# A change to a kernel

A Trainium2 kernel in raw Bass. Each change is traced through the code before it is run; then its result is given, and at the end why.

## The inputs

From the reference program:

~~~python
kernel_name = 'mk_vit_tower_d1_tok_img768_r4_f00210'
~~~

The reference program's inputs, by name, type and shape:

~~~text
x: float32 [16, 3, 64, 64]
L0_tok_W0: float32 [64, 48]
L0_tok_b0: float32 [64]
L0_tok_W1: float32 [64, 192]
L0_tok_b1: float32 [64]
L0_tok_W2: float32 [64, 768]
L0_tok_b2: float32 [64]
L0_tok_Wf: float32 [192, 192]
L0_tok_bf: float32 [192]
L0_tok_idx0: int32 [4096]
L0_tok_idx1: int32 [1024]
L0_tok_idx2: int32 [256]
L0_attn_W_attn: float32 [192, 576]
L0_attn_b_attn: float32 [576]
L0_attn_W_proj: float32 [192, 192]
L0_attn_b_proj: float32 [192]
L0_ffn_weights_in: float32 [21, 192]
L0_ffn_weights_out: float32 [21, 192]
~~~

## The kernel

This version passes the check below. Parts that the changes do not touch are left out, as marked.

~~~python
import concourse.bass as bass
from concourse import mybir
from contextlib import ExitStack
B, CH, IMG = 16, 3, 64
GP, EMB = 16, 64
D = 3 * EMB
S = IMG * IMG // GP
P = 128
TT = S // P
NT = B * TT
H, HS = 12, 16
HALF = D // 2
# ... lines 13 to 22 left out
PARTS = 3
KQ = 6 * HS
KM = KQ + 2
# ... lines 26 to 32 stand in the diff
class Image:
    def __init__(self, pair, off):
        self.pair, self.off = pair, off
        number = off if isinstance(pair, int) else None
        self.first, self.second, self.late, self.last = number == 0, number == 1, number == B - 2, number == B - 1
    def __add__(self, n):
        return Image(self.pair, self.off + n)
    def __sub__(self, n):
        return Image(self.pair, self.off - n)
    def count(self, per, more=0):
        return self.pair * (2 * per) + (self.off * per + more)
def vit_tower_kernel(nc, x0, x1, x2, ix0, ix1, ix2, w0, w1t, w2t, wft, bcol, bf,
# ... lines 45 to 51 left out
    with ctx:
        def sb(name, shape, dt=fp32):
            return ctx.enter_context(nc.sbuf_tensor(name, shape, dt))
        def sem(name):
            return ctx.enter_context(nc.semaphore(name))
# ... lines 57 to 90 left out
        PART = [sb(f"PART{i}", [HALF, 4, S], bf16) for i in range(PARTS)]
        RES = sb("RES", [HALF, 4, S])
        QS = [sb(f"QS{i}", [KM, H, S], bf16) for i in range(RING)]
        KS = [sb(f"KS{i}", [KM, H, S], bf16) for i in range(RING)]
# ... lines 95 to 97 left out
        MT = sb("MT", [2 * HG, G, S], bf16)
# ... lines 99 to 121 left out
        PT = sb("PT", [P, SU, 512])
# ... lines 123 to 137 left out
        ld_first = sem("ld_first")
        g2r_ok = sem("g2r_ok")
        ht_ps, ht_ok = sem("ht_ps"), sem("ht_ok")
        ld_idx, ld_const, ld_interp, ld_z2 = sem("ld_idx"), sem("ld_const"), sem("ld_interp"), sem("ld_z2")
        g2_in, g1_in = sem("g2_in"), sem("g1_in")
        g1r_ok, g0r_ok = sem("g1r_ok"), sem("g0r_ok")
        g0_in = [sem(f"g0_in{t}") for t in range(TT)]
        pe_a, pe_d = sem("pe_a"), sem("pe_d")
        act_a, dve_d = sem("act_a"), sem("dve_d")
        va_init = sem("va_init")
        stat, var_ok, sd_ok, rstd_ok, nmr_ok = sem("stat"), sem("var_ok"), sem("sd_ok"), sem("rstd_ok"), sem("nmr_ok")
        xn_ok, xt_ps, xnt_ok, qk_ps, p0_ok, r_ok, p1_ok, p2_ok = [
            sem(n) for n in ("xn_ok", "xt_ps", "xnt_ok", "qk_ps", "p0_ok", "r_ok", "p1_ok", "p2_ok")]
        stacked = [sem(f"stacked_{w}") for w in "qk"]
# ... lines 152 to 158 stand in the diff
            sem(n) for n in ("w6_ok", "x2p_ok", "lgt_ok", "lt_ps", "ch_ok", "cr_ok", "cm_ok", "c6_ok")]
        st2_ok, mv2_ok = sem("st2_ok"), sem("mv2_ok")
        ld_ones = sem("ld_ones")
        bpv_ps, bpv_ok, hb_ok = sem("bpv_ps"), sem("bpv_ok"), sem("hb_ok")
        x2_ok, x2t_ps, x2t_ok, lg_ps, lg_ok, ge_ok, tree = [
            sem(n) for n in ("x2_ok", "x2t_ps", "x2t_ok", "lg_ps", "lg_ok", "ge_ok", "tree")]
        co_ok, cot_ps, cot_ok, o_ps, o_ok = [
            sem(n) for n in ("co_ok", "cot_ps", "cot_ok", "o_ps", "o_ok")]
        out_ok = sem("out_ok")
# ... lines 168 to 180 left out
        def _(sp):
            for t, src in ((I2, ix2), (I1, ix1), (I0, ix0)):
                sp.dma_start(t[:, :], src).then_inc(ld_idx, 16)
            sp.dma_start(ID[:, :], identf).then_inc(ld_first, 16)
            for h in range(2):
                sp.dma_start(W2S[h * F2:(h + 1) * F2, :, :],
                             w2t[h * GP // 2 * F2:(h + 1) * GP // 2 * F2, :].rearrange("(g f) e -> f g e", g=GP // 2)).then_inc(ld_first, 16)
            sp.dma_start(W1S[:, :, :], w1t.rearrange("(g f) e -> f g e", g=2)).then_inc(ld_first, 16)
            sp.dma_start(WFS[:, :, :], wft.rearrange("(l e) o -> e l o", l=3)).then_inc(ld_first, 16)
            sp.dma_start(W0S[:, :], w0).then_inc(ld_first, 16)
            sp.dma_start(BC[:, :], bcol).then_inc(ld_first, 16)
            for t, src in ((BFB, bf), (BP, bp)):
                sp.dma_start(t[:, :], src.rearrange("(a n) -> a n", a=1).broadcast_to([P, D])).then_inc(ld_const, 16)
            sp.dma_start(LH[GP * F0:P, :, :].rearrange("k (b t) n -> k b (t n)", b=B),
                         interp.rearrange("k (a n) -> k a n", a=1).broadcast_to([T2 + T1, B, S])).then_inc(ld_interp, 16)
            sp.dma_start(BVC[:, :], bvc).then_inc(ld_const, 16)
            sp.dma_start(BQK[:, :], bqk).then_inc(ld_const, 16)
            sp.dma_start(WQ[:, 0, :], wa[0:P, 0:2 * D]).then_inc(ld_const, 16)
            sp.dma_start(WQ[REST:P, 1, :], wa[P:D, 0:2 * D]).then_inc(ld_const, 16)
            for t, src, c in ((WV, wa, 2 * D), (WP, wp, 0)):
                sp.dma_start(t[:, 0, :], src[REST:D, c:c + D]).then_inc(ld_const, 16)
                sp.dma_start(t[0:REST, 1, :], src[0:REST, c:c + D]).then_inc(ld_const, 16)
            sp.dma_start(WIN[:, :, :], wint.rearrange("(k p) n -> p k n", k=2)).then_inc(ld_const, 16)
            sp.dma_start(WEX, wext).then_inc(ld_const, 16)
            sp.dma_start(SEL[:, :], sel).then_inc(ld_const, 16)
            sp.dma_start(IDB[:, :], identb).then_inc(ld_const, 16)
            sp.dma_start(MASKQ[:, :, :], maskq.rearrange("q (a k) -> q a k", a=1).broadcast_to([P, 4, P])).then_inc(ld_const, 16)
            for i in range(RING):
                sp.dma_start(KS[i][KQ:KM, :, :].rearrange("r h s -> r (h s)"), onesk).then_inc(ld_ones, 16)
            sp.wait_ge(act_a, 6)
# ... lines 211 to 247 stand in the diff
                             HT[:, QD * k:QD * (k + 1), :]).then_inc(out_ok, 16)
            sp.wait_ge(out_ok, 16 * NQ)
        @block.gpsimd
        def _(pool):
# ... lines 252 to 260 left out
            for i in range(VRING):
                pool.memset(VA[i][:, :, :, HS:32], 0.0).then_inc(va_init, 1)
            pool.wait_ge(va_init, VRING)
            for i in range(VRING):
                pool.memset(VA[i][:, :, :, HS:HS + 1], 1.0).then_inc(va_init, 1)
            pool.memset(CARRY[:, :], 0.0).then_inc(va_init, 1)
            pool.wait_ge(va_init, 2 * VRING + 1)
            def low(b, w):
                pool.wait_ge(p1_ok, b.count(2, w + 1))
                pool.tensor_tensor(PART[2][:, 2 * w:2 * w + 2, :], RES[:, 2 * w:2 * w + 2, :], PART[1][:, 2 * w:2 * w + 2, :],
                                   ALU.subtract).then_inc(p2_ok, 1)
            def biased(b):
                pool.wait_ge(xn_ok, b.count(1, 1))
                if b.first:
                    pool.wait_ge(bpv_ok, 1)
                hv = HT[:, TT * b.off:TT * (b.off + 1), :]
                pool.tensor_tensor(hv, hv, BPV[:, :].rearrange("p (a d) -> p a d", a=1).broadcast_to([P, TT, D]), ALU.add).then_inc(hb_ok, 1)
            def causal(b, g, own):
                n = 2 * g + own
                if not (b.first and n == 0):
                    pool.wait_ge(carried, b.count(6, n))
                pool.wait_ge(exp_ok, b.count(SU, 3 * g + 2 + own))
                pool.tensor_tensor(CARRY[:, 1:2], CARRY[:, 0:1], CARRY[:, 0:1], ALU.add).then_inc(carried, 1)
                for r in ([0, 1], [2])[own]:
                    n = 2 if r < 2 else 4
# ... lines 286 to 313 stand in the diff
                pool.wait_ge(nmr_ok, 4 if k < NQ - 1 else 5)
                if k >= XQ:
                    pool.wait_ge(x2t_ps, k - XQ + 1)
# ... lines 317 to 324 left out
        def _(act):
# ... lines 326 to 359 left out
            def front(b):
                act.wait_ge(xt_ps, b.count(1, 1))
                nc.scalar.copy(XNT[:, :, :], BANK[MB][:, :].rearrange("p (k s) -> p k s", k=2)).then_inc(xnt_ok, 1)
            def norm(b):
                act.wait_ge(nmr_ok, 2 if b.off < 2 else 3)
                if not b.first:
                    act.wait_ge(xt_ps, b.count(1))
                for t in range(TT):
                    k = TT * b.off + t
                    ins = nc.scalar.activation(XN[:, t, :], HT[:, k, :], ACT.Identity, bias=NMR[:, k:k + 1], scale=RSTD[:, k:k + 1])
                ins.then_inc(xn_ok, 1)
            def values(b):
                act.wait_ge(v_ps, b.count(1, 1))
                if b.first:
                    act.wait_ge(va_init, 2 * VRING)
                if b.off >= VRING:
                    act.wait_ge(av_ps, (b - VRING + 1).count(3))
                nc.scalar.copy(VA[b.off % VRING][:, :, :, 0:HS], BANK[MA][:, 0:2 * D].rearrange("p (t h d) -> p t h d", t=TT, h=H)).then_inc(v_ok, 1)
            def first_part(b, w):
                act.wait_ge(qk_ps, b.count(2, w + 1))
                if not b.first:
                    act.wait_ge(stacked[w], b.count(6 * 16))
                for m in range(2):
                    ins = nc.scalar.activation(PART[0][:, 2 * w + m, :], BANK[MB][0:HALF, m * S:(m + 1) * S],
                                               ACT.Identity, bias=BQK[:, 2 * w + m:2 * w + m + 1])
                ins.then_inc(p0_ok, 1)
            def middle(b, w):
                act.wait_ge(r_ok, b.count(2, w + 1))
                nc.scalar.copy(PART[1][:, 2 * w:2 * w + 2, :], RES[:, 2 * w:2 * w + 2, :]).then_inc(p1_ok, 1)
            def outputs_t(b):
                act.wait_ge(t2_ps, b.count(1, 1))
                nc.scalar.copy(ONT[:, :, :], BANK[MA][:, :].rearrange("p (k s) -> p k s", k=2)).then_inc(ont_ok, 1)
            def out_group(b, late):
                if not b.first and not late:
                    act.wait_ge(t1_ps, b.count(2))
                if late:
                    act.wait_ge(av_ps, b.count(3, 3))
                    nc.scalar.copy(OT[:, 2, :], BANK[O_BANK[1]][:, 0:S]).then_inc(ot_ok, 1)
                else:
                    act.wait_ge(av_ps, b.count(3, 2))
                    nc.scalar.copy(OT[:, 0:2, :], BANK[O_BANK[0]][:, :].rearrange("p (g s) -> p g s", g=2)).then_inc(ot_ok, 1)
            def exp(b, par, v):
                act.wait_ge(st_ps, b.count(SU, v + 1))
                if not b.first and v % 3 == 0:
                    act.wait_ge(av_ps, (b - 1).count(3, v // 3 + 1))
                nc.scalar.activation(PT[:, v, :], BANK[T_BANK[(SU * par + v) % 2]][:, :], ACT.Exp, scale=SCALE).then_inc(exp_ok, 1)
            def maxima(b, g):
# ... lines 407 to 441 stand in the diff
            for t in range(TT):
                patches_t(t, 0)
                patches_t(t, 1)
# ... lines 445 to 456 left out
            norm(Image(0, 0))
            front(Image(0, 0))
            tokens(1, 4)
            act.wait_ge(ld_const, 16 * N_CONST)
            first_part(Image(0, 0), 0)
            tokens(1, 5)
            tokens(1, 6)
            middle(Image(0, 0), 0)
            first_part(Image(0, 0), 1)
            tokens(1, 7)
            middle(Image(0, 0), 1)
            norm(Image(0, 1))
# ... lines 469 to 480 stand in the diff
            def tokens_t(k):
                act.wait_ge(x2t_ps, k + 1)
                if k >= 2:
# ... lines 484 to 508 left out
            exp(last, 1, 6)
# ... lines 510 to 539 left out
        def _(dve):
# ... lines 541 to 591 left out
            def row_max(b, par, u):
                dve.wait_ge(s_ps, b.count(SU, u + 1))
                if u % 3 == 0 and not b.first:
                    dve.wait_ge(mp_ok, (b - 1).count(G, u // 3 + 1))
                bank = BANK[S_BANK[(SU * par + u) % 2]]
                g, r = u // 3, u % 3
                if r == 0:
                    nc.vector.reduce_max(MX[:, 0, HG * g:HG * (g + 1)], bank[:, :].rearrange("p (h k) -> p h k", h=4), AX.X).then_inc(max_ok, 1)
                else:
                    nc.vector.reduce_max(MX[:, 1, HG * g + 2 * r - 2:HG * g + 2 * r], bank[:, :].rearrange("p (h k) -> p h k", h=2), AX.X).then_inc(max_ok, 1)
            def rest(b, w):
                dve.wait_ge(p0_ok, b.count(2, w + 1))
                if not b.first:
                    dve.wait_ge(p2_ok, (b - 1).count(2, w + 1))
                for m in range(2):
                    ins = nc.vector.scalar_tensor_tensor(RES[:, 2 * w + m, :], BANK[MB][0:HALF, m * S:(m + 1) * S],
                                                         BQK[:, 2 * w + m:2 * w + m + 1], PART[0][:, 2 * w + m, :], ALU.add, ALU.subtract)
                ins.then_inc(r_ok, 1)
            def normalise(b, t):
                dve.wait_ge(t1_ps, b.count(2, t + 1))
                o = BANK[T1_BANK[t]][:, 0:3 * P].rearrange("p (h c) -> p h c", h=H)
                nc.vector.reciprocal(RC[:, t, :], o[:, :, HS]).then_inc(rc_ok, 1)
                dve.wait_ge(rc_ok, b.count(2, t + 1))
                nc.vector.tensor_tensor(ON[:, t, :].rearrange("p (h c) -> p h c", h=H), o[:, :, 0:HS],
                                        RC[:, t, :].rearrange("p (h a) -> p h a", a=1).broadcast_to([P, H, HS]), ALU.mult).then_inc(on_ok, 1)
            def minus_max(b, g):
                dve.wait_ge(max_ok, b.count(SU, 3 * g + 3))
                if not b.first:
                    dve.wait_ge(mt_ps, (b - 1).count(G, g + 1))
                mx = MX[:, :, HG * g:HG * (g + 1)]
                nc.vector.tensor_scalar(MP[:, g, :, 0, :], mx, -1.0, None, ALU.mult).then_inc(mh_ok, 1)
                dve.wait_ge(mh_ok, b.count(G, g + 1))
                nc.vector.scalar_tensor_tensor(MP[:, g, :, 1, :], mx, -1.0, MP[:, g, :, 0, :], ALU.mult, ALU.subtract).then_inc(mp_ok, 1)
            def residual(b):
                dve.wait_ge(pj_ps, b.count(1, 1))
                dve.wait_ge(hb_ok, b.count(1, 1))
                hv = HT[:, TT * b.off:TT * (b.off + 1), :]
                nc.vector.tensor_tensor(hv, BANK[MA][:, 0:2 * D].rearrange("p (t d) -> p t d", t=2), hv, ALU.add).then_inc(h2_ok, 1)
            def residual_statistics(b):
                dve.wait_ge(h2_ok, b.count(1, 1))
                for t in range(TT):
                    nc.vector.bn_stats(ST2[:, t, :], HT[:, TT * b.off + t, :]).then_inc(st2_ok, 1)
# ... lines 634 to 646 stand in the diff
                minus_max(b, 1)
# ... lines 648 to 659 stand in the diff
                    residual_statistics(b - 2)
            patches(0)
            for q in range(B // 2):
# ... lines 663 to 672 left out
            rest(Image(0, 0), 0)
            statistics(1, 5)
            statistics(1, 6)
            rest(Image(0, 0), 1)
# ... lines 677 to 688 left out
            nc.vector.tensor_tensor(WPART[:, 2, :], WR, WPART[:, 1, :], ALU.subtract).then_inc(w6_ok, 1)
            dve.wait_ge(w6_ok, 4)
            nc.vector.tensor_scalar(W6[:, :], WPART[:, 0, :], SEL[:, 0:1], None, ALU.mult).then_inc(w6_ok, 1)
# ... lines 692 to 703 stand in the diff
            rstd(4, slice(0, lim))
            def norm2(k):
                dve.wait_ge(nmr_ok, 4 if k < NQ - 1 else 5)
# ... lines 707 to 782 left out
        def _(pe):
# ... lines 784 to 862 left out
                ins.then_inc(ht_ps, 1)
            def xn_t(b):
# ... lines 865 to 880 stand in the diff
                for m in range(2):
                    nc.tensor.matmul(BANK[MB][0:HALF, m * S:(m + 1) * S], WQ[:, 0, (2 * w + m) * HALF:(2 * w + m + 1) * HALF],
# ... lines 883 to 886 left out
            def values_wait(b):
                pe.wait_ge(xnt_ok, b.count(1, 1))
                if b.first:
                    pe.wait_ge(ht_ok, B)
                elif b.second:
# ... lines 892 to 899 stand in the diff
            def values_narrow(b, t):
                return nc.tensor.matmul(BANK[MA][:, t * D:(t + 1) * D], XNT[0:REST, 0, t * P:(t + 1) * P], WV[0:REST, 1, :],
                                        start=False, stop=True, skip_group_check=True)
            def project_wait(b):
                pe.wait_ge(ont_ok, b.count(1, 1))
                if b.off + 2 < B:
                    pe.wait_ge(mt_ok, G * (b.off + 2) + 1)
# ... lines 907 to 912 left out
            def queries_and_values(b):
                qk_wait(b, 0)
                qk_wide(b, 0)
                values_wait(b)
                values_wide(b)
                for x in range(2):
                    q = qk_narrow(b, 0, x)
                    v = values_narrow(b, x)
                q.then_inc(qk_ps, 1)
                v.then_inc(v_ps, 1)
            def keys_and_project_wide(b, old):
# ... lines 924 to 926 left out
                if old is not None:
                    project_wait(old)
                    project_wide(old)
            def keys_and_project_narrow(b, old):
                for x in range(2):
                    if b is not None:
                        q = qk_narrow(b, 1, x)
                    if old is not None:
                        p = project_narrow(old, x)
                if b is not None:
                    q.then_inc(qk_ps, 1)
                if old is not None:
                    p.then_inc(pj_ps, 1)
            def keys_and_project(b, old):
                keys_and_project_wide(b, old)
                keys_and_project_narrow(b, old)
            def scores(b, par, u):
                n = SU * par + u
                if b.first:
                    if u >= 2:
                        pe.wait_ge(max_ok, u - 1)
                else:
                    pe.wait_ge(max_ok, b.count(SU, u - 1))
                bank = BANK[S_BANK[n % 2]]
                g, r = u // 3, u % 3
                if r == 0:
                    for j in range(HG):
                        h = HG * g + j
                        nc.tensor.matmul(bank[:, j * P:(j + 1) * P], QS[b.off % RING][0:KQ, h, 0:P], KS[b.off % RING][0:KQ, h, 0:P], start=j == 0, stop=False)
                    nc.tensor.matmul(bank[:, :], IDB[:, :], MASKQ[:, :, :].rearrange("p a k -> p (a k)"), start=False, stop=True).then_inc(s_ps, 1)
                else:
                    for j in range(2):
                        h = HG * g + 2 * (r - 1) + j
# ... lines 960 to 981 stand in the diff
                ins.then_inc(mt_ps, 1)
            def scores_t(b, par, v):
                if b.first:
                    if v >= 2:
                        pe.wait_ge(exp_ok, v - 1)
                else:
                    pe.wait_ge(exp_ok, b.count(SU, v - 1))
# ... lines 989 to 995 stand in the diff
                        ins = nc.tensor.matmul(bank[:, j * S:(j + 1) * S], KS[b.off % RING][:, h, 0:P], QS[b.off % RING][:, h, :], start=j == 0, stop=j == 1)
                else:
                    for j in range(HG):
                        h = HG * g + j
                        ins = nc.tensor.matmul(bank[:, j * P:(j + 1) * P], KS[b.off % RING][:, h, P:S], QS[b.off % RING][:, h, P:S], start=j == 0, stop=j == HG - 1)
                ins.then_inc(st_ps, 1)
            def weighted(b, par, g):
                pe.wait_ge(cut_ok, b.count(SU, 3 * g + 3))
                if g == 0 and not b.first:
                    pe.wait_ge(ot_ok, (b - 1).count(2, 1))
                if g == 2 and not b.first:
                    pe.wait_ge(on_ok, b.count(2))
                if g == 0:
                    pe.wait_ge(v_ok, b.count(1, 1))
                bank = BANK[O_BANK[g // 2]]
                c = (g % 2) * S
                for j in range(4):
                    nc.tensor.matmul(bank[32 * j:32 * j + 32, c:c + S], VA[b.off % VRING][:, 0, 4 * g + j, :],
                                     PT[:, 3 * g + j // 2, (j % 2) * S:(j % 2 + 1) * S], start=True, stop=False, skip_group_check=True)
                for j in range(4):
                    ins = nc.tensor.matmul(bank[32 * j:32 * j + 32, c + P:c + S], VA[b.off % VRING][:, 1, 4 * g + j, :],
                                           PT[:, 3 * g + 2, j * P:(j + 1) * P], start=False, stop=True, skip_group_check=True)
                ins.then_inc(av_ps, 1)
            def out_t(b, t):
                pe.wait_ge(ot_ok, b.count(2, 2))
                if t == 1:
                    pass
                elif b.first:
                    pe.wait_ge(mt_ok, b.count(G, G + 1))
                else:
                    pe.wait_ge(h2_ok, b.count(1))
                for g in range(3):
                    ins = nc.tensor.transpose(BANK[T1_BANK[t]][:, g * P:(g + 1) * P], OT[:, g, t * P:(t + 1) * P], ID[:, :])
                ins.then_inc(t1_ps, 1)
            def on_t(b):
                pe.wait_ge(on_ok, b.count(2, 2))
                for k in range(2):
                    for t in range(TT):
# ... lines 1034 to 1080 stand in the diff
                patches_t(t, 0)
                patches_t(t, 1)
                tokens(t, 0)
# ... lines 1084 to 1091 left out
            xn_t(Image(0, 0))
# ... lines 1093 to 1100 left out
            keys_and_project(Image(0, 0), None)
# ... lines 1102 to 1106 left out
            pe.wait_ge(r_ok, 2)
            nc.tensor.matmul(BANK[7][:, 0:D], BVC[:, 0:1].broadcast_to([P, P]), WP[:, 0, :], start=True, stop=False)
            nc.tensor.matmul(BANK[7][:, 0:D], BVC[0:REST, 1:2].broadcast_to([REST, P]), WP[0:REST, 1, :], start=False, stop=True).then_inc(bpv_ps, 1)
            pe.wait_ge(bpv_ok, 1)
            xn_t(Image(0, 1))
# ... lines 1112 to 1123 stand in the diff
                if k >= 2:
                    pe.wait_ge(x2p_ok, k - 1)
                if k == 0:
                    pe.wait_ge(max_ok, SU * B)
                elif k == 2:
                    pe.wait_ge(exp_ok, SU * B)
# ... lines 1130 to 1136 left out
            def logits(k):
                pe.wait_ge(x2t_ok, 2 * (k + 1))
                if k == 0:
                    pe.wait_ge(mt_ok, G * B)
# ... lines 1141 to 1147 left out
            def logits_back(k):
                pe.wait_ge(lgt_ok, k + 1)
                u = k // (NQ // 2)
                if k % (NQ // 2) == 0:
                    if u == 0:
                        pe.wait_ge(ot_ok, 2 * B - 1)
# ... lines 1154 to 1206 left out
            pe.wait_ge(w6_ok, 4 + PARTS)
# ... lines 1208 to 1235 left out
        by = a.reshape(a.shape[:-1] + (2, H // 2, 2, HS))
# ... lines 1237 to 1270 left out
~~~

## The check

Each version is built for the chip and then run in the instruction-level simulator with its race detector on. The run must end, and the outputs must be finite and agree with the reference within bounds. A version can fail by a data race, a semaphore race, a deadlock, NaN or inf, wrong values, a read of memory that it has not written, or a refusal by the build. The simulator fills memory that was never written with NaN and refuses most reads of bytes that still belong to an earlier tile. The race detector takes semaphore waits and drains, with what follows from them, as order. Queue order serves between TensorE's matmuls and transposes, except in the row-tile case below; on another engine it does not order a compute instruction's write after an earlier compute instruction's read, whatever the distance. It also counts as data races, when nothing orders them, two engines on one PSUM bank and 32-partition quadrant, reads included; two matmuls from different row tiles of one tiling mode into one bank and quadrant; and two Pool instructions in which different Q7 cores both read or both write the same 16 partitions, the cores being counted from each operand's start partition. A wait on an engine's compute instruction covers its earlier compute instructions. Most reads of SBUF or PSUM bytes last written under another tensor's name are refused, padding included.

## Change 1, to the kernel above

~~~diff
--- before.py
+++ after.py
@@ -26,7 +26,7 @@
 G = 3
 HG = H // G
 SU = 9
-VRING, RING = 3, 3
+VRING, RING = 4, 3
 REST = D - P
 SCALE = 0.25
 TERMS = (((0, 1, 2), (3, 4), (5,)), ((0, 3, 5), (1, 4), (2,)))
@@ -152,7 +152,8 @@
         v_ps, v_ok = sem("v_ps"), sem("v_ok")
         s_ps, max_ok, mh_ok, mp_ok, mt_ps, mt_ok = [
             sem(n) for n in ("s_ps", "max_ok", "mh_ok", "mp_ok", "mt_ps", "mt_ok")]
-        st_ps, exp_ok, av_ps, ot_ok, m_in, cut_ok, carried = [sem(n) for n in ("st_ps", "exp_ok", "av_ps", "ot_ok", "m_in", "cut_ok", "carried")]
+        st_ps, exp_ok, av_ps, ot_ok, cut_ok, carried = [sem(n) for n in ("st_ps", "exp_ok", "av_ps", "ot_ok", "cut_ok", "carried")]
+        m_in = [sem(f"m_in{g}") for g in range(G)]
         t1_ps, rc_ok, on_ok, t2_ps, ont_ok, pj_ps, h2_ok = [
             sem(n) for n in ("t1_ps", "rc_ok", "on_ok", "t2_ps", "ont_ok", "pj_ps", "h2_ok")]
         w6_ok, x2p_ok, lgt_ok, lt_ps, ch_ok, cr_ok, cm_ok, c6_ok = [
@@ -211,37 +212,45 @@
             for b in range(B):
                 r = (b % 8) * T2
                 sp.dma_start(RH[GP * F0:GP * F0 + T2, b, :], Z2[r:r + T2, b // 8, :]).then_inc(ld_z2, 16)
-            def step(b, par, has_front, has_own=True):
-                f = b + 1
-                def stack(w, n, dst):
-                    if has_front:
-                        sp.wait_ge((p0_ok, p1_ok, p2_ok)[n], f.count(2, w + 1))
-                        for k in TERMS[w][n]:
-                            sp.dma_start(dst[HS * k:HS * (k + 1), :, :].rearrange("r h s -> r (h s)"),
-                                         PART[n][:, 2 * w:2 * w + 2, :].rearrange("p m s -> p (m s)")).then_inc(stacked[w], 16)
-                def maxima(g):
-                    if has_own:
-                        sp.wait_ge(mt_ok, b.count(G, g + 1))
-                        sp.dma_start(QS[b.off % RING][KQ:KM, HG * g:HG * (g + 1), :],
-                                     MT[:, g, :]).then_inc(m_in, 16)
-                if has_front and b.off >= RING - 1:
-                    sp.wait_ge(st_ps, SU * (b.off - RING + 2))
-                stack(0, 0, QS[f.off % RING])
-                stack(0, 1, QS[f.off % RING])
-                maxima(0)
-                stack(0, 2, QS[f.off % RING])
-                stack(1, 0, KS[f.off % RING])
-                stack(1, 1, KS[f.off % RING])
-                maxima(1)
-                stack(1, 2, KS[f.off % RING])
-                maxima(2)
-            step(Image(0, -1), 1, True, False)
-            step(Image(0, 0), 0, True)
-            step(Image(0, 1), 1, True)
-            for n in range(2, B - 2):
-                step(Image(0, n), n % 2, True)
-            step(Image(0, B - 2), 0, True)
-            step(Image(0, B - 1), 1, False)
+            def stack(f, w, n):
+                sp.wait_ge((p0_ok, p1_ok, p2_ok)[n], f.count(2, w + 1))
+                dst = (QS, KS)[w][f.off % RING]
+                for k in TERMS[w][n]:
+                    sp.dma_start(dst[HS * k:HS * (k + 1), :, :].rearrange("r h s -> r (h s)"),
+                                 PART[n][:, 2 * w:2 * w + 2, :].rearrange("p m s -> p (m s)")).then_inc(stacked[w], 16)
+            def maxima(b, g):
+                sp.wait_ge(mt_ok, b.count(G, g + 1))
+                sp.dma_start(QS[b.off % RING][KQ:KM, HG * g:HG * (g + 1), :], MT[:, g, :]).then_inc(m_in[g], 16)
+            for w in range(2):
+                for part in range(PARTS):
+                    stack(Image(0, 0), w, part)
+            for w in range(2):
+                for part in range(PARTS):
+                    stack(Image(0, 1), w, part)
+                    if (w, part) == (0, 1):
+                        maxima(Image(0, 0), 0)
+            maxima(Image(0, 0), 1)
+            stack(Image(0, 2), 0, 0)
+            stack(Image(0, 2), 0, 1)
+            stack(Image(0, 2), 0, 2)
+            maxima(Image(0, 0), 2)
+            for part in range(PARTS):
+                stack(Image(0, 2), 1, part)
+            for n in range(1, B):
+                b, f = Image(0, n), Image(0, n + 2)
+                if n + 2 < B:
+                    sp.wait_ge(st_ps, SU * n)
+                    stack(f, 0, 0)
+                maxima(b, 0)
+                if n + 2 < B:
+                    stack(f, 0, 1)
+                    stack(f, 0, 2)
+                    stack(f, 1, 0)
+                maxima(b, 1)
+                if n + 2 < B:
+                    stack(f, 1, 1)
+                    stack(f, 1, 2)
+                maxima(b, 2)
             for k in range(NQ):
                 sp.wait_ge(o_ok, 2 * k + 2)
                 sp.dma_start(out[QD * k * P:QD * (k + 1) * P, :].rearrange("(t p) d -> p t d", p=P),
@@ -286,28 +295,26 @@
                     e = PT[:, 3 * g + r, :].rearrange("p (h q) -> p h q", h=n)[:, :, 0:P]
                     pool.affine_select(out=e, in_=e, compare_op=ALU.is_ge, fill=0.0, base=0,
                                        pattern=[[0, n], [1, P]], channel_multiplier=-1).then_inc(cut_ok, 1)
-            def step(b, has_front, has_back):
-                if has_back:
+            def step(b):
+                f = b + 2
+                if not b.first:
                     causal(b - 1, 2, 0)
-                if has_front:
-                    low(b + 1, 0)
-                if has_back:
+                if f.off < B:
+                    low(f, 0)
+                if not b.first:
                     causal(b - 1, 2, 1)
-                if has_front:
-                    low(b + 1, 1)
                 causal(b, 0, 0)
                 causal(b, 0, 1)
                 biased(b)
+                if f.off < B:
+                    low(f, 1)
                 causal(b, 1, 0)
                 causal(b, 1, 1)
-            low(Image(0, 0), 0)
-            low(Image(0, 0), 1)
-            step(Image(0, 0), True, False)
-            step(Image(0, 1), True, True)
-            for n in range(2, B - 2):
-                step(Image(0, n), True, True)
-            step(Image(0, B - 2), True, True)
-            step(Image(0, B - 1), False, True)
+            for n in range(2):
+                low(Image(0, n), 0)
+                low(Image(0, n), 1)
+            for n in range(B):
+                step(Image(0, n))
             causal(Image(0, B - 1), 2, 0)
             causal(Image(0, B - 1), 2, 1)
             for k in range(2, NQ):
@@ -407,35 +414,58 @@
                 act.wait_ge(mt_ps, b.count(G, g + 1))
                 bank = MA if g == 0 else MB
                 nc.scalar.copy(MT[:, g, :], BANK[bank][0:2 * HG, 0:S // 2].bitcast(bf16)).then_inc(mt_ok, 1)
-            def step(b, par, has_ahead, has_front, has_back, has_old):
+            def first_step():
+                b = Image(0, 0)
+                first_part(b + 1, 0)
+                values(b + 1)
+                maxima(b, 0)
+                middle(b + 1, 0)
+                norm(b + 2)
+                first_part(b + 1, 1)
+                middle(b + 1, 1)
+                maxima(b, 1)
+                front(b + 2)
+                exp(b, 0, 0)
+                norm(b + 3)
+                exp(b, 0, 1)
+                exp(b, 0, 2)
+                first_part(b + 2, 0)
+                values(b + 2)
+                exp(b, 0, 3)
+                middle(b + 2, 0)
+                exp(b, 0, 4)
+                first_part(b + 2, 1)
+                middle(b + 2, 1)
+                front(b + 3)
+                maxima(b, 2)
+                exp(b, 0, 5)
+            def step(b, par):
+                f = b + 2
+                has_front, has_ahead, has_back = f.off < B, f.off + 1 < B, True
                 if has_front:
-                    first_part(b + 1, 0)
-                    values(b + 1)
-                if has_back:
-                    exp(b - 1, 1 - par, 6)
-                    exp(b - 1, 1 - par, 7)
-                    out_group(b - 1, False)
-                    exp(b - 1, 1 - par, 8)
+                    first_part(f, 0)
+                    values(f)
+                exp(b - 1, 1 - par, 6)
+                exp(b - 1, 1 - par, 7)
+                out_group(b - 1, False)
+                exp(b - 1, 1 - par, 8)
                 maxima(b, 0)
                 if has_front:
-                    middle(b + 1, 0)
-                if has_ahead:
-                    norm(b + 2)
-                if has_front:
-                    first_part(b + 1, 1)
-                if has_back:
-                    out_group(b - 1, True)
+                    middle(f, 0)
+                    first_part(f, 1)
+                out_group(b - 1, True)
                 exp(b, par, 0)
                 maxima(b, 1)
                 exp(b, par, 1)
                 if has_front:
-                    middle(b + 1, 1)
+                    middle(f, 1)
+                if has_ahead:
+                    norm(f + 1)
                 exp(b, par, 2)
                 if has_ahead:
-                    front(b + 2)
+                    front(f + 1)
                 exp(b, par, 3)
-                if has_back:
-                    outputs_t(b - 1)
+                outputs_t(b - 1)
                 exp(b, par, 4)
                 maxima(b, 2)
                 exp(b, par, 5)
@@ -469,12 +499,9 @@
             values(Image(0, 0))
             front(Image(0, 1))
             deviations(3, ODD)
-            step(Image(0, 0), 0, True, True, False, False)
-            step(Image(0, 1), 1, True, True, True, False)
-            for n in range(2, B - 2):
-                step(Image(0, n), n % 2, True, True, True, True)
-            step(Image(0, B - 2), 0, False, True, True, True)
-            step(Image(0, B - 1), 1, False, False, True, True)
+            first_step()
+            for n in range(1, B):
+                step(Image(0, n), n % 2)
             last = Image(0, B - 1)
             lim = NT - QD
             deviations(4, slice(0, lim))
@@ -634,13 +661,33 @@
                 dve.wait_ge(st2_ok, b.count(2, 2))
                 for t in range(TT):
                     nc.vector.bn_aggr(MV[:, TT * b.off + t, :], ST2[:, t, :]).then_inc(mv2_ok, 1)
-            def step(b, par, has_ahead, has_front, has_back, has_old):
+            def first_step():
+                b = Image(0, 0)
+                row_max(b, 0, 0)
+                row_max(b, 0, 1)
+                rest(b + 1, 0)
+                row_max(b, 0, 2)
+                minus_max(b, 0)
+                row_max(b, 0, 3)
+                rest(b + 1, 1)
+                row_max(b, 0, 4)
+                row_max(b, 0, 5)
+                minus_max(b, 1)
+                row_max(b, 0, 6)
+                row_max(b, 0, 7)
+                rest(b + 2, 0)
+                row_max(b, 0, 8)
+                minus_max(b, 2)
+                rest(b + 2, 1)
+            def step(b, par):
+                f = b + 2
+                has_front, has_old = f.off < B, b.off >= 2
                 row_max(b, par, 0)
                 row_max(b, par, 1)
                 row_max(b, par, 2)
                 minus_max(b, 0)
                 if has_front:
-                    rest(b + 1, 0)
+                    rest(f, 0)
                 row_max(b, par, 3)
                 row_max(b, par, 4)
                 row_max(b, par, 5)
@@ -648,12 +695,11 @@
                 if has_old:
                     residual(b - 2)
                 if has_front:
-                    rest(b + 1, 1)
+                    rest(f, 1)
                 row_max(b, par, 6)
                 row_max(b, par, 7)
-                if has_back:
-                    normalise(b - 1, 0)
-                    normalise(b - 1, 1)
+                normalise(b - 1, 0)
+                normalise(b - 1, 1)
                 row_max(b, par, 8)
                 minus_max(b, 2)
                 if has_old:
@@ -692,12 +738,9 @@
             for n in range(1, PARTS):
                 dve.wait_ge(w6_ok, 4 + n)
                 nc.vector.scalar_tensor_tensor(W6[:, :], WPART[:, n, :], SEL[:, n:n + 1], W6[:, :], ALU.mult, ALU.add).then_inc(w6_ok, 1)
-            step(Image(0, 0), 0, True, True, False, False)
-            step(Image(0, 1), 1, True, True, True, False)
-            for n in range(2, B - 2):
-                step(Image(0, n), n % 2, True, True, True, True)
-            step(Image(0, B - 2), 0, False, True, True, True)
-            step(Image(0, B - 1), 1, False, False, True, True)
+            first_step()
+            for n in range(1, B):
+                step(Image(0, n), n % 2)
             dve.wait_ge(mv2_ok, 2 * (B - 2))
             lim = NT - QD
             variances(slice(0, lim))
@@ -865,16 +908,20 @@
                 pe.wait_ge(xn_ok, b.count(1, 1))
                 if b.second:
                     pe.wait_ge(r_ok, 2)
+                elif b.off == 2:
+                    pe.wait_ge(mt_ok, 2)
+                elif b.off == 3:
+                    pe.wait_ge(r_ok, 6)
                 elif not b.first:
-                    pe.wait_ge(mt_ok, (b - 2).count(G, 2))
+                    pe.wait_ge(mt_ok, (b - 3).count(G, 2))
                 for k in range(2):
                     for t in range(TT):
                         ins = nc.tensor.transpose(BANK[MB][:, k * S + t * P:k * S + (t + 1) * P], XN[:, t, k * REST:k * REST + P], ID[:, :])
                 ins.then_inc(xt_ps, 1)
             def qk_wait(b, w):
                 pe.wait_ge(xnt_ok, b.count(1, 1))
-                if w == 0 and not (b.first or b.second):
-                    pe.wait_ge(mt_ok, (b - 2).count(G, G))
+                if w == 0 and b.off > 2:
+                    pe.wait_ge(mt_ok, (b - 3).count(G, G))
                 if w == 1:
                     pe.wait_ge(r_ok, b.count(2, 1))
             def qk_wide(b, w):
@@ -892,8 +939,10 @@
                     pe.wait_ge(v_ok, 1)
                 elif b.off == 2:
                     pe.wait_ge(mt_ok, 1)
+                elif b.off == 3:
+                    pe.wait_ge(v_ok, 3)
                 else:
-                    pe.wait_ge(ont_ok, b.off - 2)
+                    pe.wait_ge(ont_ok, b.off - 3)
             def values_wide(b):
                 for t in range(TT):
                     nc.tensor.matmul(BANK[MA][:, t * D:(t + 1) * D], XNT[:, 1, t * P:(t + 1) * P], WV[:, 0, :], start=t == 0, stop=False, skip_group_check=True)
@@ -960,22 +1009,28 @@
                         nc.tensor.matmul(bank[:, j * S:(j + 1) * S], QS[b.off % RING][0:KQ, h, P:S], KS[b.off % RING][0:KQ, h, :], start=j == 0, stop=False)
                     nc.tensor.matmul(bank[:, :].rearrange("p (h k) -> p h k", h=2)[:, :, P:S], IDB[:, :], MASKQ[:, 0:2, :],
                                      start=False, stop=True).then_inc(s_ps, 1)
-            def max_t(b, g, has_ahead=False):
+            def max_t(b, g):
                 pe.wait_ge(mp_ok, b.count(G, g + 1))
                 bank = MA if g == 0 else MB
-                if g == 0 and not b.last:
-                    pe.wait_ge(v_ok, b.count(1, 2))
-                elif g == 0:
-                    pe.wait_ge(ont_ok, (b - 1).count(1))
-                if g == 1 and not b.last:
-                    pe.wait_ge(r_ok, b.count(2, 4))
-                if g == 2 and not b.last:
-                    if has_ahead:
-                        pe.wait_ge(xnt_ok, b.count(1, 3))
+                if g == 0:
+                    if b.first:
+                        pe.wait_ge(v_ok, 2)
+                    elif b.off + 2 < B:
+                        pe.wait_ge(v_ok, b.off + 3)
+                    else:
+                        pe.wait_ge(ont_ok, b.off - 1)
+                elif g == 1:
+                    if b.first:
+                        pe.wait_ge(r_ok, 4)
+                    elif b.off + 2 < B:
+                        pe.wait_ge(r_ok, 2 * (b.off + 3))
+                    else:
+                        pe.wait_ge(mt_ok, b.count(G))
+                else:
+                    if b.off + 3 < B:
+                        pe.wait_ge(xnt_ok, b.off + 4)
                     else:
                         pe.wait_ge(mt_ok, b.count(G, 2))
-                if g > 0 and b.last:
-                    pe.wait_ge(mt_ok, b.count(G, 0 if g == 1 else 2))
                 for t in range(TT):
                     ins = nc.tensor.transpose(BANK[bank][0:2 * HG, t * P // 2:(t + 1) * P // 2].bitcast(bf16),
                                               MP[:, g, t, :, :].rearrange("p a h -> p (a h)"), IDB[:, :])
@@ -989,7 +1044,7 @@
                 bank = BANK[T_BANK[(SU * par + v) % 2]]
                 g, r = v // 3, v % 3
                 if r == 0:
-                    pe.wait_ge(m_in, b.count(G * 16, 16 * (g + 1)))
+                    pe.wait_ge(m_in[g], b.count(16, 16))
                 if r < 2:
                     for j in range(2):
                         h = HG * g + 2 * r + j
@@ -1034,47 +1089,73 @@
                         c = (REST, 0)[k]
                         ins = nc.tensor.transpose(BANK[MA][:, k * S + t * P:k * S + (t + 1) * P], ON[:, t, c:c + P], ID[:, :])
                 ins.then_inc(t2_ps, 1)
-            def step(b, par, has_ahead, has_front, has_back, has_old):
-                ahead, old = b + 1 if has_front else None, b - 2 if has_old else None
+            def first_step():
+                b = Image(0, 0)
+                queries_and_values(b + 1)
+                for w in range(2):
+                    pe.wait_ge(stacked[w], 6 * 16)
+                scores(b, 0, 0)
+                scores(b, 0, 1)
+                scores(b, 0, 2)
+                scores(b, 0, 3)
+                max_t(b, 0)
+                keys_and_project(b + 1, None)
+                scores(b, 0, 4)
+                scores(b, 0, 5)
+                scores(b, 0, 6)
+                max_t(b, 1)
+                xn_t(b + 2)
+                scores_t(b, 0, 0)
+                scores_t(b, 0, 1)
+                scores(b, 0, 7)
+                queries_and_values(b + 2)
+                scores_t(b, 0, 2)
+                scores(b, 0, 8)
+                scores_t(b, 0, 3)
+                keys_and_project(b + 2, None)
+                scores_t(b, 0, 4)
+                weighted(b, 0, 0)
+                xn_t(b + 3)
+                max_t(b, 2)
+                scores_t(b, 0, 5)
+            def step(b, par):
+                f = b + 2
+                has_front, has_ahead, has_old = f.off < B, f.off + 1 < B, b.off >= 2
+                ahead, old = f if has_front else None, b - 2 if has_old else None
                 for w in range(2):
                     pe.wait_ge(stacked[w], b.count(6 * 16, 6 * 16))
                 scores(b, par, 0)
                 scores(b, par, 1)
+                scores_t(b - 1, 1 - par, 6)
+                scores_t(b - 1, 1 - par, 7)
+                scores(b, par, 2)
                 if has_front:
-                    queries_and_values(b + 1)
-                scores(b, par, 2)
-                if has_back:
-                    scores_t(b - 1, 1 - par, 6)
-                    scores_t(b - 1, 1 - par, 7)
-                    weighted(b - 1, 1 - par, 1)
+                    queries_and_values(f)
+                weighted(b - 1, 1 - par, 1)
+                scores_t(b - 1, 1 - par, 8)
                 scores(b, par, 3)
-                if has_back:
-                    scores_t(b - 1, 1 - par, 8)
                 max_t(b, 0)
                 scores(b, par, 4)
                 keys_and_project_wide(ahead, old)
                 scores(b, par, 5)
                 if has_front or has_old:
                     keys_and_project_narrow(ahead, old)
-                if has_back:
-                    weighted(b - 1, 1 - par, 2)
+                weighted(b - 1, 1 - par, 2)
                 scores_t(b, par, 0)
                 scores_t(b, par, 1)
                 max_t(b, 1)
                 scores(b, par, 6)
                 scores(b, par, 7)
-                if has_back:
-                    out_t(b - 1, 0)
-                    out_t(b - 1, 1)
+                out_t(b - 1, 0)
+                out_t(b - 1, 1)
                 scores_t(b, par, 2)
                 scores(b, par, 8)
                 if has_ahead:
-                    xn_t(b + 2)
+                    xn_t(f + 1)
                 scores_t(b, par, 3)
-                if has_back:
-                    on_t(b - 1)
+                on_t(b - 1)
                 scores_t(b, par, 4)
-                max_t(b, 2, has_ahead)
+                max_t(b, 2)
                 weighted(b, par, 0)
                 scores_t(b, par, 5)
             for t in range(TT):
@@ -1112,12 +1193,9 @@
             pe.wait_ge(act_a, 17)
             pe.wait_ge(ht_ok, B)
             pe.wait_ge(ld_ones, 16 * RING)
-            step(Image(0, 0), 0, True, True, False, False)
-            step(Image(0, 1), 1, True, True, True, False)
-            for n in range(2, B - 2):
-                step(Image(0, n), n % 2, True, True, True, True)
-            step(Image(0, B - 2), 0, False, True, True, True)
-            step(Image(0, B - 1), 1, False, False, True, True)
+            first_step()
+            for n in range(1, B):
+                step(Image(0, n), n % 2)
             last = Image(0, B - 1)
             def tokens_t(k):
                 pe.wait_ge(x2_ok, k + 1)
~~~

### Trace

1. Hunks in order.
 - `VRING` 3→4 (VA gets a fourth slot; `va_init` counts follow it).
 - `m_in` becomes three semaphores.
 - SP: `stack` runs two images ahead; `maxima` increments `m_in[g]`; the wait is `st_ps >= SU*n`.
 - Pool: `low(f, ·)` with f = b+2, the second one after `biased`.
 - ACT, DVE: new `first_step`, and steps with f = b+2.
 - PE: new waits in `xn_t`, `qk_wait`, `values_wait`, `max_t`, `scores_t`; a new `first_step`, and a step with `queries_and_values(f)` after `scores_t(b-1, 7)`. Banks MA, MB; tiles XN, XNT, QS, KS.

2. VA ring. Would three slots have sufficed, and do four fit the counts? `values(f)` waits `av_ps >= (f-VRING+1).count(3)`. At step 2, f=4 needs av_ps 3, which is image 0, whose `weighted(0,2)` stands in step 1. Slot 3 is zeroed and given ones by `for i in range(VRING)`, and `values(0)` waits 2*VRING = 8. The CARRY memset also increments, but last on Pool, after all eight. VA's declaration is left out; the growth is one slot, and the total cannot be formed.

3. QS/KS ring of 3 at distance 2. Image n+2 overwrites image n-1. SP at n waits `st_ps >= 9n`, so every `scores_t` of image n-1 is complete, and `scores` and the waits on `m_in` and `stacked` stand before the last of those on PE. For n=1, slot 0 receives image 3 after st_ps 9. Does that wait block `maxima(1,0)`? `scores_t(0,8)` stands on PE before `max_t(1,0)`, so it does not. The tail b=14,15 needs no new wait: n=12 and 13 already covered images 11 and 12.

4. Can `stacked[w] >= 96(b+1)` be met by image b+1's DMAs? `first_part(f, w)` waits `stacked[w] >= 96f` before it writes PART[0], and `stack(f, w, ·)` waits p0/p1/p2, which all follow from it. Image f's increments therefore start only after 96f has arrived. The same chain protects PART[1] and PART[2] against DMAs still reading them: first_part → `rest` → `middle` → `low`. RES is held by `p2_ok >= (b-1).count(2, w+1)`.

5. `m_in[g] >= 16(b+1)`. One DMA per image feeds each semaphore. The next needs `mt_ok` of (b+1,g), thus PE's `max_t(b+1,g)`, which stands after `scores_t(b,3g)` with its wait: g=0,1 in step b, g=2 early in step b+1. No two are in flight on one semaphore. ACT's `maxima` rewriting MT[:,g] has no wait on the DMA of its own, but its `mt_ps` wait carries the same order.

6. First step, does PE stall? `queries_and_values(1)` gives qk_ps 3; ACT `first_part(1,0)`, `values(1)` give v_ok 2; DVE `rest(1,0)` gives r_ok 3. `scores` 2 and 3 need max_ok 1 and 2, which DVE gives before `rest`. `max_t(0,0)` needs mp_ok 1 and v_ok 2. `keys_and_project(1)` needs r_ok 3. `scores` 6 needs max_ok 5, after `rest(1,1)`, which needs p0_ok 4; ACT passes `norm(2)` on xt_ps 2 and reaches it. `max_t(0,1)`: r_ok 4. `xn_t(2)`: xn_ok 3, mt_ok 2, so MB has been read.

7. First step, second half. `front(2)` gives xnt_ok 3; XNT's readers for image 1 precede `xn_t(2)` on PE. `queries_and_values(2)`: mt_ok 1 frees MA. ACT `first_part(2,0)` follows `exp` 2, and stacked[0] 192 needs Pool `low(1,0)`, issued before its steps. `keys_and_project(2)` needs r_ok 5: DVE `rest(2,0)` follows `row_max` 7, whose scores are already out. `weighted(0,0)` needs cut_ok 3; Pool first does `low(2,0)` on p1_ok 5, given by `middle(2,0)`, which needs r_ok 5 only. `xn_t(3)` waits r_ok 6 (`rest(2,1)`, the last MB reader) and xn_ok 4. `max_t(0,2)` waits xnt_ok 4, given by `front(3)`, which precedes `maxima(0,2)` on ACT. No cycle here.

8. Step 1. Does ACT's `first_part(3,0)`, placed before `exp(0,6)`, close a ring? PE reaches `queries_and_values(3)` after `scores_t(0,6)`, `scores_t(0,7)`, which need exp_ok 5 and 6; six exps were done in the first step. m_in[2] 16 needs SP past `stack(2,0,2)`: `low(2,0)` done. The MB wait is `mt_ok >= 3`, the MA wait v_ok 3. stacked[0] 288 needs image 2's DMAs, already issued. `weighted(0,1)` needs cut_ok 6: exp_ok 6 and `low(2,1)`, fed by `middle(2,1)` in the first step. `out_group(0)` follows. The ring stays open.

9. Middle step b, MA sequence: values(b+2), max_t(b,0), project(b-2), out_t, on_t(b-1).
 - `values_wait(f)`: ont_ok ≥ f-3 = b-1, i.e. `outputs_t(b-2)` of step b-1.
 - `max_t(b,0)`: v_ok ≥ b+3 is values(b+2).
 - `project_wait`: mt_ok ≥ 3b+1.
 - `out_t`: h2_ok ≥ b-1, which residual(b-2) supplies.
 T1_BANK's definition is left out.

10. MB sequence in step b: qk(f,0), qk(f,1), max_t(b,1), xn_t(f+1), max_t(b,2). The waits are mt_ok 3b, r_ok 2f+1, r_ok 2(b+3), mt_ok 3b+2 from `(b - 3).count(G, 2)` with image b+3, and xnt_ok b+4. Each names the last reader of the bank, so no two engines meet there. `norm(f+1)` waits xt_ps f+1 before it rewrites XN.

11. Middle step, cycles. SP reaches `maxima(b,1)` after `stack(f,1,0)`; `first_part(f,1)` precedes `exp(b,0)`, and `low(f,0)` needs only exp(b-1,7). `stack(f,1,2)` needs `low(f,1)`, after exp(b,2) and biased(b); only `maxima(b,2)` stands behind it, wanted by `scores_t(b,6)` in step b+1. On DVE `normalise` stands between `row_max` 7 and 8; PE gives `out_t` before `scores` 8. `carried` keeps its order of six per image.

12. End. Step 12 runs the last `xn_t(15)` and `max_t(12,2)` waits xnt_ok 16. Step 13 has no ahead: mt_ok 41 frees MB. Steps 14 and 15 have no front: `ont_ok >= b-1` and `mt_ok >= 3b` replace v_ok and r_ok. `residual_statistics` runs for images 0..13, so mv2_ok 28 = 2*(B-2) is met.

13. Operands. No access pattern is new apart from ring indices; DMA sources and destinations keep their forms. The DMA page of the Trainium skill says that only the full count means landed, and that in-flight DMAs sharing a semaphore can satisfy early waits; steps 4 and 5 respect that.

14. Weighing. No fault was found. The riskiest access is SP's write of image n+2 into the slot of image n-1, closed by `sp.wait_ge(st_ps, SU * n)`; next is the shared `stacked[w]`, closed by first_part's wait. What remains open is left-out code: the SBUF total and the bank numbers. The forecast is a pass.

Verdict before the run: it passes the check (chance of passing: 84 in 100).

### Result

The version passed the check.

## Why change 1 passed

A near version failed with a semaphore race:

~~~text
SemaphoreRace: SP (I-137) increments semaphore 146:m_in from 16 to 32 and is not ordered after PE (I-3818)'s wait for it >= 16, which can be met by SP (I-124) (incremented it to 16) and also by this update: on hardware the wait may pass after either.
~~~

From that version to this one:

~~~diff
--- before.py
+++ after.py
@@ -153,5 +153,6 @@
         s_ps, max_ok, mh_ok, mp_ok, mt_ps, mt_ok = [
             sem(n) for n in ("s_ps", "max_ok", "mh_ok", "mp_ok", "mt_ps", "mt_ok")]
-        st_ps, exp_ok, av_ps, ot_ok, m_in, cut_ok, carried = [sem(n) for n in ("st_ps", "exp_ok", "av_ps", "ot_ok", "m_in", "cut_ok", "carried")]
+        st_ps, exp_ok, av_ps, ot_ok, cut_ok, carried = [sem(n) for n in ("st_ps", "exp_ok", "av_ps", "ot_ok", "cut_ok", "carried")]
+        m_in = [sem(f"m_in{g}") for g in range(G)]
         t1_ps, rc_ok, on_ok, t2_ps, ont_ok, pj_ps, h2_ok = [
             sem(n) for n in ("t1_ps", "rc_ok", "on_ok", "t2_ps", "ont_ok", "pj_ps", "h2_ok")]
@@ -220,5 +221,5 @@
             def maxima(b, g):
                 sp.wait_ge(mt_ok, b.count(G, g + 1))
-                sp.dma_start(QS[b.off % RING][KQ:KM, HG * g:HG * (g + 1), :], MT[:, g, :]).then_inc(m_in, 16)
+                sp.dma_start(QS[b.off % RING][KQ:KM, HG * g:HG * (g + 1), :], MT[:, g, :]).then_inc(m_in[g], 16)
             for w in range(2):
                 for part in range(PARTS):
@@ -435,8 +436,8 @@
                 exp(b, 0, 4)
                 first_part(b + 2, 1)
-                exp(b, 0, 5)
                 middle(b + 2, 1)
                 front(b + 3)
                 maxima(b, 2)
+                exp(b, 0, 5)
             def step(b, par):
                 f = b + 2
@@ -1044,5 +1045,5 @@
                 g, r = v // 3, v % 3
                 if r == 0:
-                    pe.wait_ge(m_in, b.count(G * 16, 16 * (g + 1)))
+                    pe.wait_ge(m_in[g], b.count(16, 16))
                 if r < 2:
                     for j in range(2):
~~~

The change could most easily have broken on the `maxima` completions. The new `first_step` on PE issues `max_t(b, 1)` before `scores_t(b, 0, 0)`. With one `m_in`, image 0's second DMA could raise it while PE still waited for >= 16. The message says so: I-137's 16 to 32 is not ordered after PE I-3818's wait, which I-124 can also meet. These are groups 1 and 0 of image 0: only `maxima` raises `m_in`, and those are its first two calls on SP.

The kernel before change 1 shared `m_in` too, but issued `scores_t(b, par, 0)`, with its wait, before `max_t(b, 1)`.

Now `.then_inc(m_in[g], 16)` and `pe.wait_ge(m_in[g], b.count(16, 16))` give each group its own count. The next increment of `m_in[g]` needs `max_t(b+1, g)`, behind that wait on PE. The rule comes from the message; the Trainium skill's DMA page agrees that DMAs sharing a semaphore can pass a wait early.

The move of `exp(b, 0, 5)` behind `front(b + 3)` matters too. Earlier it would wait for `scores_t(b, 0, 5)`, behind `max_t(b, 2)`, which waits for `front(b + 3)`'s `xnt_ok` 4: a hang by the code, though the near version, which has that order, is shown failing only by the race.

On a chip. No chip run of this version is shown, and a pass in the simulator leaves that open.

The trace in hindsight. The forecast was right. Step 5 decided it: one DMA per image feeds each `m_in[g]`, and the next sits behind PE's wait. It did not note that `first_step` issues `max_t(b, 1)` ahead of `scores_t(b, 0, 0)`, which makes one shared `m_in` race as the code stands.

Step 7, "needs r_ok 5 only": `middle(2,0)` also stands behind `exp(b, 0, 3)`, which needs st_ps 4. Step 11, "`low(f,0)` needs only exp(b-1,7)": it also waits p1_ok 2f+1 from `middle(f,0)`, which on ACT follows `exp(b-1,8)`. Neither closes a ring.

Step 7 left out where `exp(0,5)` stands. The SBUF total and bank numbers rested on left-out lines; the pass settles them for the check.

To carry over. When a prologue is reordered around a semaphore that several DMAs share, check that each later DMA's trigger still follows the consumer's wait for the earlier count, or the completion of the DMAs which that wait counts; otherwise give each stream its own semaphore.
